# A change to a kernel

A Trainium2 kernel in Tile for eight cores. Each change is traced through the code before it is run; then its result is given, and at the end why.

## The inputs

From the reference program:

~~~python
kernel_name = 'mk_prb_d1_jaxref_r8_7e4c6c'
~~~

The reference program's inputs, by name, type and shape, before any split over the cores:

~~~text
L0_attn_hidden_states: bfloat16 [4, 1024, 128]
L0_attn_Wq: bfloat16 [1024, 128]
L0_attn_Wk: bfloat16 [1024, 128]
L0_attn_Wv: bfloat16 [1024, 128]
L0_attn_Wa: bfloat16 [16, 128]
L0_attn_ba: bfloat16 [16]
L0_attn_Wb: bfloat16 [16, 128]
L0_attn_bb: bfloat16 [16]
L0_attn_conv_q_w: bfloat16 [1024, 1, 4]
L0_attn_conv_q_b: bfloat16 [1024]
L0_attn_conv_k_w: bfloat16 [1024, 1, 4]
L0_attn_conv_k_b: bfloat16 [1024]
L0_attn_conv_v_w: bfloat16 [1024, 1, 4]
L0_attn_conv_v_b: bfloat16 [1024]
L0_attn_Wg: bfloat16 [1024, 128]
L0_attn_bg: bfloat16 [1024]
L0_attn_Wo: bfloat16 [128, 1024]
L0_ffn_gate_w: bfloat16 [128, 8]
L0_ffn_gate_b: bfloat16 [8]
L0_ffn_w1: bfloat16 [8, 128, 512]
L0_ffn_b1: bfloat16 [8, 512]
L0_ffn_w2: bfloat16 [8, 512, 128]
L0_ffn_b2: bfloat16 [8, 128]
~~~

## The kernel

This version passes the check below. Parts that the changes do not touch are left out, as marked.

~~~python
from concourse import mybir
import concourse.bass as bass
from concourse.kernels.custom_comms.mesh import tile_mesh_allgather_device
F32 = mybir.dt.float32
BF = mybir.dt.bfloat16
ALU = mybir.AluOpType
ACTF = mybir.ActivationFunctionType
AX = mybir.AxisListType
GROUP = [list(range(8))]
NEG = -30000.0
def input_shard_spec():
    b = ("core_a", "core_b")
# ... lines 13 to 24 left out
def bc(ap, shape):
    return ap.to_broadcast(shape)
def kernel(tc, ins, outs):
# ... lines 28 to 31 left out
    NT = 8
# ... lines 33 to 35 left out
    with st:
        P = lambda name, bufs=1: st.enter_context(tc.sbuf_pool(name=name, bufs=bufs))
        cst = P("cst")
        per = P("per")
        wk = P("wk", 2)
        w1p = P("w1p", 1)
        dr = st.enter_context(tc.tile_pool(name="dr", bufs=1, space=bass.MemoryType.DRAM))
        ps = st.enter_context(tc.psum_pool(name="ps", bufs=1))
        NB = {"n": 3, "s": 3, "g": 2}
# ... lines 45 to 51 stand in the diff
        cw = {}
        for n in ("k", "v", "q"):
            cw[n] = per.tile([128, 4, 4], BF, name="cw" + n)
            (nc.scalar if n == "k" else nc.gpsimd).dma_start(out=cw[n][:], in_=A[f"conv_{n}_w"].rearrange("(t p) o k -> p t (o k)", p=128))
        for n in ("k", "v", "q", "g"):
            wraw[n] = wrawt[:, "kvqg".index(n)]
            eng = nc.sync if n in "vg" else nc.scalar
            eng.dma_start(out=wraw[n], in_=A["W" + n].rearrange("(t p) d -> p t d", p=128))
        ones = cst.tile([128, 512], BF, name="ones")
        V.memset(ones[:], 1.0)
        ident = cst.tile([128, 128], BF, name="ident")
        G.affine_select(ident[:], ones[:, 0:128], pattern=[[-1, 128]], compare_op=ALU.is_equal, fill=0.0, base=0, channel_multiplier=1)
# ... lines 64 to 71 left out
        G.memset(brow[:], 0.0)
# ... lines 73 to 86 left out
        G.memset(mb2[:], 0.0)
# ... lines 88 to 94 left out
        G.memset(blk[:], 0.0)
        G.memset(blk[0:64, 0:64], 1.0)
        G.memset(blk[64:128, 64:128], 1.0)
        tri = cst.tile([128, 128], BF, name="tri")
# ... lines 99 to 105 left out
        def tab(cls, bi):
            if act["cls"] != cls:
                act["prev"], act["cur"], act["cls"] = act["cur"], [], cls
            for p in act["prev"]:
                tc.add_manual_dep(bi.ins, p.ins.name, mybir.DependencyInfo(mybir.DependencyClass.NoSync, mybir.DependencyReason.DATA), reason="act table phase")
            act["cur"].append(bi)
            return bi
        gates = {}
        def gate(key, bi):
            if key in gates:
                tc.add_manual_dep(bi.ins, gates[key].ins.name, mybir.DependencyInfo(mybir.DependencyClass.NoSync, mybir.DependencyReason.DATA), reason="order on one engine")
            return bi
        def rsqrt(dst, src, shape, nm):
            y = wk.tile(shape, F32, name="rs_y" + nm, bufs=1)
            t = wk.tile(shape, F32, name="rs_t" + nm, bufs=1)
            V.tensor_scalar(y[:].bitcast(mybir.dt.int32), src.bitcast(mybir.dt.int32), -0.5, 1597463007.0, ALU.mult, ALU.add)
            for it in range(2):
                V.tensor_tensor(t[:], y[:], y[:], ALU.mult)
                V.tensor_tensor(t[:], t[:], src, ALU.mult)
                V.tensor_scalar(t[:], t[:], -0.5, 1.5, ALU.mult, ALU.add)
                V.tensor_tensor(dst if it == 1 else y[:], y[:], t[:], ALU.mult)
# ... lines 127 to 130 left out
        mv = per.tile([128, NT, 2], F32, name="mv")
# ... lines 132 to 138 left out
        xn = per.tile([128, NT, 128], BF, name="xn", tag="xn")
        xnT = per.tile([128, 3 + 1024], BF, name="xnT")
        V.memset(xnT[:, 0:3], 0.0)
        xT = per.tile([128, 1024], BF, name="xT", tag="xn")
        for hf in range(2):
# ... lines 144 to 166 left out
        la = per.tile([128, NT, 8], BF, name="la")
        V.tensor_scalar(la[:], sp[:, :, 0:8], -1.0, None, ALU.mult)
        WTt = per.tile([128, 3, 4, 4, 128], BF, name="WTt", tag="wtt")
        WT = {}
        def wprep(n):
            WT[n] = WTt[:, "kvq".index(n)]
            for ct in range(4):
                dg = wk.tile([128, 4, 128], BF, name="dg", tag="KG", bufs=4)
                V.tensor_tensor(dg[:], bc(ident[:, None, :], [128, 4, 128]), bc(cw[n][:, ct, :, None], [128, 4, 128]), ALU.mult)
                pw = psum([128, 4, 128], F32, "n")
                T.matmul(pw[:], lhsT=wraw[n][:, ct, :], rhs=dg[:], start=True, stop=True)
                if n == "v" and ct % 2:
                    V.tensor_copy(WT[n][:, :, ct, :], pw[:])
                else:
                    S.copy(WT[n][:, :, ct, :], pw[:])
        wprep("k")
        wprep("v")
        bcol = per.tile([128, 2, 4], F32, name="bcol")
        G.tensor_copy(bcol[:], bcol_b[:])
        mb1 = per.tile([128, 4, 4], F32, name="mb1")
        G.tensor_copy(mb1[:], mb1b[:])
        pg = psum([128, 2, 64], F32, "g")
        T.matmul(pg[:, 0, :], lhsT=tri[:], rhs=la[:].rearrange("p n h -> p (n h)"), start=True, stop=True)
        T.matmul(pg[:, 1, :], lhsT=strl[:], rhs=la[:].rearrange("p n h -> p (n h)"), start=True, stop=True)
        gam = per.tile([128, 2, NT, 8], F32, name="gam")
        tab("e1", S.activation(gam[:].rearrange("p a n h -> p a (n h)"), pg[:], ACTF.Exp))
        sqb = per.tile([128, NT, 8], F32, name="sqb")
        tab("e1", S.activation(sqb[:], sp[:, :, 8:16], ACTF.Exp, scale=-0.5))
        Kr = per.tile([128, NT, 512], BF, name="Kr")
        Vr = per.tile([128, NT, 512], BF, name="Vr")
        KQT = per.tile([128, 2, 4, 1024], BF, name="KQT")
        GT = per.tile([128, 4, 1024], BF, name="GT", tag="gt")
        yg = GT
        Krv = Kr[:].rearrange("p n (h d) -> p n h d", h=8)
        Vrv = Vr[:].rearrange("p n (h d) -> p n h d", h=8)
        ss = per.tile([128, NT, 8], F32, name="ss")
        rho = per.tile([128, NT, 8], F32, name="rho")
# ... lines 204 to 210 left out
        X2f = [per.tile([128, 8, 128], BF, name=f"X2f{i}") for i in range(2)]
        WKTp = [per.tile([128, 2, 4, 128], BF, name=f"WKTp{i}") for i in range(3)]
        TT2f = [per.tile([128, 8, 128], BF, name=f"TT2f{i}") for i in range(3)]
# ... lines 214 to 220 stand in the diff
            return f"t{bof[n]}" if n == b[0] else f"x{b[0]}"
        def first(key, bi, done):
# ... lines 223 to 265 stand in the diff
        def sumsq(which, n, sq):
            pq = psum([128, 8, 64], F32, "gs"[1 - which])
# ... lines 268 to 278 stand in the diff
            for i in range(2):
                pe = psum([128, 512], F32, "g")
                T.matmul(pe[:], lhsT=strl[:], rhs=le[:, i * 4:i * 4 + 4, :], start=True, stop=False)
                T.matmul(pe[:], lhsT=ident[:], rhs=negm[:], start=False, stop=True)
                tab(cls, S.activation(E[:, i * 4:i * 4 + 4, :].rearrange("p a b -> p (a b)"), pe[:], ACTF.Exp))
            yield
        def prepG(n, cls):
            lx = wk.tile([128, 8, 64], BF, name="lx", bufs=1)
            gates[f"lx{n}"] = G.tensor_copy(lx[:], bc(la[:, n, :, None], [128, 8, 64]))
            pb = psum([128, 4, 128], F32, "g")
            for hp in range(4):
                T.matmul(pb[:, hp, :], lhsT=lx[:, 2 * hp:2 * hp + 2, :].rearrange("p r d -> p (r d)"), rhs=tri[:], start=True, stop=True)
            GBs[n] = wk.tile([128, 4, 128], BF, name="GB", tag="GB", bufs=4)
            tab(cls, S.activation(GBs[n][:], pb[:], ACTF.Exp))
            yield
        def prepA(n, tg):
            t0 = n * 128
            g0 = (n % 4) * 8
            E = Es[n]
            b = bof[n]
            pt = psum([128, 4, 128], BF, tg)
            for hp in range(4):
                T.transpose(pt[:, hp, :], Kr[:, n, hp * 128:hp * 128 + 128], ident[:])
            S.copy(KQT[:, 0, :, t0:t0 + 128], pt[:])
            yield
            for par in range(2):
# ... lines 305 to 321 stand in the diff
            g0 = (n % 4) * 8
            E, PT = Es[n], PTs[n // 4]
            for par in range(2):
                rows = slice(par * 64, par * 64 + 64)
                pm = psum([128, 4, 128], F32, tg)
                for hp in range(4):
                    T.matmul(pm[:, hp, :], lhsT=KQT[rows, 0, hp, t0:t0 + 128], rhs=KQT[rows, 1, hp, t0:t0 + 128], start=True, stop=True)
                S.copy(PT[:, g0 + par:g0 + 8:2, :], pm[:])
# ... lines 330 to 336 stand in the diff
            yield
            KG = wk.tile([128, 8, 64], BF, name="KG", tag="KG", bufs=4)
            Kt = wk.tile([128, 8, 64], BF, name="Kt", bufs=4)
            tl[n] = (KG, Kt)
# ... lines 341 to 346 stand in the diff
            cpt = cpts[b]
            Ad = wk.tile([128, 33, 32], BF, name="Ad", tag="AT", bufs=1)
            V.transpose(Ad[:, 0:32, :], cpt[:].rearrange("p g t -> p t g"))
            yield
            Td = wk.tile([128, 33, 32], BF, name="Td", bufs=1)
            Tf = Td[:].rearrange("p a b -> p (a b)")
            G.memset(Td[:], 0.0)
            G.memset(Tf[:, 0:1024:33], 1.0)
            def diag16(t):
                return t[:].rearrange("p a b -> p (a b)").rearrange("p (b x) -> p b x", b=2)[:, :, 0:512].rearrange("p b (t s) -> p b t s", s=32)
            Tv, Av = diag16(Td), diag16(Ad)
            for r in range(15):
                m, w = 15 - r, r + 1
                tmp = wk.tile([128, 2, 15, 16], BF, name="tmp", bufs=2)
                V.tensor_tensor(tmp[:, :, 0:m, 0:w], bc(Av[:, :, r + 1:16, r:r + 1], [128, 2, m, w]), bc(Tv[:, :, r:r + 1, 0:w], [128, 2, m, w]), ALU.mult)
                V.tensor_tensor(Tv[:, :, r + 1:16, 0:w], Tv[:, :, r + 1:16, 0:w], tmp[:, :, 0:m, 0:w], ALU.subtract)
                if r % 2:
                    yield
            Tc = wk.tile([128, 32, 32], BF, name="Tc", tag="cT", bufs=1)
            TTc = wk.tile([128, 32, 32], BF, name="TTc", tag="AT", bufs=1)
# ... lines 367 to 373 stand in the diff
                gates[f"t{b}"] = V.tensor_copy(TTe[r, gs, c0:c0 + 32], TTc[r, gs, :])
            for r, c0, c1 in qs:
                (S.copy if c1 else G.tensor_copy)(TTec[r, gs, c1:c1 + 32], TTc[r, gs, :])
            yield
        def newton(n):
            g0 = (n % 4) * 8
            Xc = wk.tile([128, 8, 64], BF, name="Xc", bufs=2)
            T1 = wk.tile([128, 8, 64], BF, name="T1c", bufs=2)
            TT1 = wk.tile([128, 8, 64], BF, name="TT1c", bufs=2)
            X, X2, TT2 = Xf[n % 2], X2f[n % 2], TT2f[n % 3]
# ... lines 384 to 388 left out
            i2 = bc(ident2[:, None, :], [128, 8, 64])
            a, tec, ttec, tte = AIT[:, g0:g0 + 8], Tec[:, g0:g0 + 8], TTec[:, g0:g0 + 8], TTe[:, g0:g0 + 8]
            lo, hi = slice(0, 64), slice(64, 128)
            pp = mm(a, tec)
            V.tensor_tensor(Xc[:], i2, pp[:], ALU.subtract)
            yield
            for q in (lo, hi):
                G.tensor_copy(X[q, :, q], Xc[q])
            pp = mm(tte, Xc)
            S.copy(T1[:], pp[:])
            yield
            pp = mm(a, T1)
            for q in (lo, hi):
                gates[f"x{n}"] = V.tensor_tensor(X2[q, :, q], bc(ident2[q, None, :], [64, 8, 64]), pp[q], ALU.subtract)
            pp = mm(X, ttec)
            S.copy(TT1[:], pp[:])
            yield
            pp = mm(X2, TT1)
            for q in (lo, hi):
                S.copy(TT2[q, :, q], pp[q])
            yield
            pw = psum([128, 4, 128], F32, "n")
            KG = tl[n][0]
            for par in range(2):
                for hp in range(4):
                    T.matmul(pw[par * 64:par * 64 + 64, hp, :], lhsT=KG[:, 2 * hp + par, :], rhs=TT2[:, 2 * hp + par, :], start=(hp == 0), stop=True, skip_group_check=True)
            WKT = WKTp[n % 3]
            for cp in range(2):
                q = slice(cp * 64, cp * 64 + 64)
                S.activation(WKT[:, cp, :, q], pw[:, :, q], ACTF.Copy, scale=-1.0)
            W2[n] = (WKT, TT2)
            yield
        def pair(ap):
            return ap.rearrange("p (h r) d -> p h (r d)", r=2)
        def scan(n):
            WKT, TT2 = W2[n]
            Kt, GB, PT = tl[n][1], GBs[n], PTs[n // 4]
            g0 = (n % 4) * 8
            t0 = n * 128
            U = wk.tile([128, 8, 64], BF, name="U", bufs=2)
            pu = psum([128, 8, 64], F32, "s")
            for h in range(8):
                T.matmul(pu[:, h, :], lhsT=TT2[:, h, :], rhs=Vrv[:, n, h, :], start=(h == 0), stop=False, skip_group_check=True)
            po = None
            first = True
            for cp in range(2):
                c = 2 * n + cp
                H0, H1 = Hbs[c % NH], Hbs[(c + 1) % NH]
# ... lines 437 to 443 stand in the diff
                yield
                if c < 15:
                    ph = psum([128, 4, 128], F32, "s")
                    for hp in range(4):
                        T.matmul(ph[:, hp, :], lhsT=dgm[:, hp, :], rhs=H0[:, hp, :], start=(hp == 0), stop=False, skip_group_check=True)
                    for hp in range(4):
                        T.matmul(ph[:, hp, :], lhsT=pair(Kt[rows])[:, hp], rhs=pair(U[rows])[:, hp], start=False, stop=True, skip_group_check=True)
                    V.tensor_tensor(H1[:], ph[:], bc(blk[:, None, :], [128, 4, 128]), ALU.mult)
                if po is None:
                    po = psum([128, 4, 128], F32, "s")
                for hp in range(4):
                    T.matmul(po[:, hp, cp * 64:cp * 64 + 64], lhsT=H0[:, hp, :], rhs=KQT[:, 0, hp, t0 + cp * 64:t0 + cp * 64 + 64], start=first, stop=False, skip_group_check=True)
                    first = False
                yield
            usq = wk.tile([128, 8, 64], BF, name="usq", bufs=1)
            S.activation(usq[:], pu[:], ACTF.Square)
            for hp in range(4):
                for par in range(2):
                    T.matmul(po[par * 64:par * 64 + 64, hp, :], lhsT=U[:, 2 * hp + par, :], rhs=PT[:, g0 + 2 * hp + par, :], start=False, stop=True, skip_group_check=True)
            V.tensor_tensor(yg[:, :, t0:t0 + 128], po[:], GT[:, :, t0:t0 + 128], ALU.mult)
            sumsq(0, n, usq)
            yield
        def sequential():
            for ct in range(4):
                for hf in range(2):
                    pq = psum([128, 512], F32, "g")
                    T.matmul(pq[:], lhsT=WgT[:, ct, :], rhs=xnT[:, 3 + hf * 512:3 + hf * 512 + 512], start=True, stop=True)
                    S.activation(GT[:, ct, hf * 512:hf * 512 + 512], pq[:], ACTF.Silu, bias=bcol[:, 1, ct:ct + 1])
# ... lines 472 to 474 left out
            aa = wk.tile([128, NT, 8], F32, name="aa", tag="sxy", bufs=1)
            S.activation(aa[:], sp[:, :, 0:8], ACTF.Exp, scale=-1.0)
            nc.sync.dma_start(out=ad[:, :].rearrange("(n p) h -> p n h", p=128), in_=aa[:])
            VT = KQT[:, 0]
            for n in range(NT):
                pt = psum([128, 4, 128], BF, "g")
                for hp in range(4):
                    T.transpose(pt[:, hp, :], KQT[:, 1, hp, n * 128:n * 128 + 128], ident[:])
                qs = wk.tile([128, 512], BF, name="qs", tag="ksq")
                V.tensor_copy(qs[:], pt[:].rearrange("p a b -> p (a b)"))
                nc.sync.dma_start(out=qd[n * 128:n * 128 + 128, :], in_=qs[:])
                nc.sync.dma_start(out=kd[n * 128:n * 128 + 128, :], in_=Kr[:, n, :])
                pt = psum([128, 4, 128], BF, "g")
                for hp in range(4):
                    T.transpose(pt[:, hp, :], Vr[:, n, hp * 128:hp * 128 + 128], ident[:])
# ... lines 490 to 493 left out
            with tc.For_i(0, 1024, 1) as t:
                kq = wk.tile([128, 2, 4, 64], BF, name="kq", tag="ksq")
                ab = wk.tile([128, 4], F32, name="ab", tag="ab", bufs=1)
                uu = wk.tile([128, 3, 4], F32, name="uu", tag="uu", bufs=1)
                for par in range(2):
                    r = slice(par * 64, par * 64 + 64)
                    for j, d in enumerate((kd, qd)):
                        nc.sync.dma_start(out=kq[r, j], in_=bc(d[bass.ds(t, 1), :].rearrange("o (h r d) -> o r h d", r=2, d=64)[:, par], [64, 4, 64]))
                    nc.sync.dma_start(out=ab[r, :], in_=bc(ad[bass.ds(t, 1), :].rearrange("o (h r) -> o r h", r=2)[:, par], [64, 4]))
                V.tensor_tensor(w, st_, kq[:, 0], ALU.mult)
                V.tensor_reduce(uu[:, 0], w, AX.X, ALU.add)
                V.tensor_tensor(uu[:, 0], uu[:, 0], ab[:], ALU.mult)
                V.tensor_tensor(uu[:, 1], VT[:, :, bass.ds(t, 1)].rearrange("p h o -> p (h o)"), uu[:, 0], ALU.subtract)
                V.tensor_tensor(st_, st_, bc(ab[:, :, None], [128, 4, 64]), ALU.mult)
                V.tensor_tensor(w, kq[:, 0], bc(uu[:, 1, :, None], [128, 4, 64]), ALU.mult)
                V.tensor_tensor(st_, st_, w, ALU.add)
                V.tensor_scalar(st_, st_, -5.0, 5.0, ALU.max, ALU.min)
                V.tensor_tensor(w, st_, kq[:, 1], ALU.mult)
                V.tensor_reduce(uu[:, 2], w, AX.X, ALU.add)
                V.tensor_tensor(yg[:, :, bass.ds(t, 1)], uu[:, 2, :, None], GT[:, :, bass.ds(t, 1)], ALU.mult)
        def drive(*gs):
            gs = [g if isinstance(g, tuple) else (g, 1) for g in gs]
            while gs:
                keep_ = []
                for g, k in gs:
                    alive = True
                    for _ in range(k):
                        if next(g, g) is g:
                            alive = False
                            break
                    if alive:
                        keep_.append((g, k))
                gs = keep_
        def pri(off, g):
            g = g() if callable(g) else g
            while True:
                with tc.high_priority(off):
                    if next(g, g) is g:
                        return
                yield
        def chain(*gs):
            for g in gs:
                yield from (g() if callable(g) else g)
        def both(n):
            gs = [newton(n), prepL(n)]
            while gs:
                gs = [g for g in gs if next(g, g) is not g]
                yield
# ... lines 542 to 549 stand in the diff
        utri = cst.tile([128, 128], BF, name="utri")
        G.affine_select(utri[:], ones[:, 0:128], pattern=[[1, 128]], compare_op=ALU.is_ge, fill=0.0, base=0, channel_multiplier=-1)
        srow = cst.tile([128, 2, 128], F32, name="srow")
        for i in range(2):
            G.affine_select(srow[:, i, :], ones[:, 0:128], pattern=[[0, 128]], compare_op=ALU.is_equal, fill=0.0, base=-(i * 64 + 63), channel_multiplier=1)
        ctab = cst.tile([128, 8, 10], F32, name="ctab")
        G.memset(ctab[:], 0.0)
        for b in range(1, 4):
            for r in range(0, 2 * b, 2):
                G.memset(ctab[:, 2 * b:2 * b + 2, r:r + 1], 1.0)
        for p in range(8):
# ... lines 561 to 568 stand in the diff
        for ct in range(4):
            T.transpose(pt[:, ct, :], wraw["g"][:, ct, :], ident[:])
            T.transpose(pt[:, 4 + ct, :], wo[:, ct, :], ident[:])
        V.tensor_copy(WgT[:], pt[:, 0:4, :])
# ... lines 573 to 575 left out
        for hf in range(2):
            pt = psum([128, 4, 128], BF, "s")
            for n4 in range(4):
                T.transpose(pt[:, n4, :], x[:, hf * 4 + n4, :], ident[:])
            gates["xT"] = V.tensor_copy(xT[:, hf * 512:hf * 512 + 512], pt[:].rearrange("p a b -> p (a b)"))
# ... lines 581 to 588 stand in the diff
                pf = psum([128, 512], F32, tg)
                T.matmul(pf[:], lhsT=mw1[:, e, f * 128:(f + 1) * 128], rhs=xnT[:, 3 + hf * 512:3 + hf * 512 + 512], start=True, stop=True)
                S.activation(hT[:, f, :], pf[:], ACTF.Relu, bias=mb1[:, e, f:f + 1])
                if f == 1:
                    yield
            yield
            po = psum([128, 4, 128], F32, tg)
            for t4 in range(4):
                for f in range(4):
                    T.matmul(po[:, t4, :], lhsT=hT[:, f, t4 * 128:(t4 + 1) * 128], rhs=mw2[:, e, f, :], start=(f == 0 and t4 == 0), stop=(f == 3), skip_group_check=True)
            for t4 in range(4):
                n = hf * 4 + t4
                V.scalar_tensor_tensor(acc[:, n, :], po[:, t4, :], wl[:, n, e:e + 1], acc[:, n, :], ALU.mult, ALU.add)
            yield
        def outproj(dst, n0, nn):
            po = psum([128, 4, 128], F32, "g")
            first = True
            for t4 in range(nn):
                n = n0 + t4
                T.matmul(po[:, t4, :], lhsT=wlT[:, n, :], rhs=mb2[:], start=first, stop=False, skip_group_check=True)
                first = False
                for hp in range(4):
                    T.matmul(po[:, t4, :], lhsT=yg[:, hp, n * 128:(n + 1) * 128], rhs=WoT[:, hp, :], start=False, stop=(hp == 3), skip_group_check=True)
            V.tensor_tensor(dst, po[:, 0:nn, :], acc[:, n0:n0 + nn, :], ALU.add)
        def exchange(part, every):
            tile_mesh_allgather_device(tc, every[:], part[:].rearrange("p n d -> p (n d)"), "R p f -> S p R f", replica_groups=GROUP)
        def finish(every, n0, nn):
            ev = every[:].rearrange("p (b h) (n d) -> p b h n d", h=2, d=128)
            for b in range(0, 4, 2):
                V.tensor_tensor(res[:, b:b + 2, n0:n0 + nn], ev[:, b:b + 2, 0], ev[:, b:b + 2, 1], ALU.add)
                for b_ in (b, b + 1):
                    (nc.sync, nc.scalar)[b_ % 2].dma_start(out=out[b_, n0 * 128:(n0 + nn) * 128].rearrange("(n p) d -> p n d", p=128), in_=res[:, b_, n0:n0 + nn])
        def routing():
            plg = psum([128, NT, 8], F32, "s")
            for n in range(NT):
                T.matmul(plg[:, n, :], lhsT=xT[:, n * 128:(n + 1) * 128], rhs=gw[:], start=(n == 0), stop=True, skip_group_check=True)
            pcs = psum([128, 2, 8], F32, "s")
# ... lines 626 to 635 stand in the diff
            mx = per.tile([128, NT, 8], F32, name="mx")
            for n in range(NT):
                V.max(mx[:, n, :], lg[:, n, :])
            sel = per.tile([128, NT, 8], BF, name="sel")
            V.tensor_tensor(sel[:], lg[:], bc(mx[:, :, 1:2], [128, NT, 8]), ALU.is_ge)
            pr = psum([128, NT + 1, 8], F32, "s")
            T.matmul(pr[:, 0:NT, :], lhsT=utri[:], rhs=sel[:], start=True, stop=False, skip_group_check=True)
            for m in range(NT):
                T.matmul(pr[:, m + 1:NT + 1, :], lhsT=ones[:, 0:128], rhs=bc(sel[:, m:m + 1, :], [128, NT - m, 8]), start=False, stop=(m == NT - 1), skip_group_check=True)
# ... lines 645 to 648 left out
            call = per.tile([128, 8, 8], F32, name="call")
            tile_mesh_allgather_device(tc, call[:], cnt[:], "R p f -> S p R f", replica_groups=GROUP)
            pre = wk.tile([128, 8, 8], F32, name="pre")
            V.tensor_tensor(pre[:], call[:], bc(csel[:, 0:8, None], [128, 8, 8]), ALU.mult)
            pfx = wk.tile([128, 8], F32, name="pfx")
            V.tensor_reduce(pfx[:], pre[:].rearrange("p r e -> p e r"), AX.X, ALU.add)
            V.tensor_tensor(rk[:, 0:NT, :], rk[:, 0:NT, :], bc(pfx[:, None, :], [128, NT, 8]), ALU.add)
            keep = wk.tile([128, NT, 8], F32, name="keep")
            V.tensor_scalar(keep[:], rk[:, 0:NT, :], 640.0, None, ALU.is_le)
# ... lines 658 to 667 stand in the diff
            V.tensor_tensor(ex[:], ex[:], bc(den[:, :, None], [128, NT, 8]), ALU.mult)
            wl2 = wk.tile([128, NT, 4], F32, name="wl2")
            V.tensor_scalar(wl[:], ex[:, :, 0:4], csel[:, 8:9], None, ALU.mult)
            V.tensor_scalar(wl2[:], ex[:, :, 4:8], csel[:, 9:10], None, ALU.mult)
            V.tensor_tensor(wl[:], wl[:], wl2[:], ALU.add)
            wlb = per.tile([128, NT, 4], BF, name="wlb")
            V.tensor_copy(wlb[:], wl[:])
            pt = psum([4, NT, 128], BF, "s")
            for n in range(NT):
# ... lines 677 to 699 stand in the diff
        evx = per.tile([128, 4096], BF, name="evx", tag="tte")
        ev1 = evx[:, 0:3072].rearrange("p (r f) -> p r f", r=8)
        ev2 = evx[:, 3072:4096].rearrange("p (r f) -> p r f", r=8)
        def send(part, ev, n0, nn):
            outproj(part[:], n0, nn)
            exchange(part, ev)
        def recv(ev, n0, nn):
            finish(ev, n0, nn)
# ... lines 708 to 714 stand in the diff
        recv(ev1, 4, 3)
        recv(ev2, 7, 1)
        pse = psum([128, 2, 128], F32, "g")
        pga = psum([128, 2, 64], F32, "g")
# ... lines 719 to 721 left out
        gend = wk.tile([128, 2, 8, 17], F32, name="gend", bufs=1)
        xend = wk.tile([128, 2, 8, 17], F32, name="xend", bufs=1)
        car = wk.tile([128, 2, 8, 17], F32, name="car", bufs=1)
# ... lines 725 to 730 left out
        V.tensor_tensor_scan(car[:].rearrange("p a h c -> p (a h c)"), gend[:].rearrange("p a h c -> p (a h c)"), xend[:].rearrange("p a h c -> p (a h c)"), 0.0, ALU.mult, ALU.add)
        sxy = wk.tile([128, 2, NT, 8], F32, name="sxy", bufs=1)
        for i in range(2):
            r = slice(i * 64, i * 64 + 64)
            for a in range(2):
                V.tensor_tensor(sxy[r, a], car[r, a, :, i:16:2].rearrange("p h n -> p n h"), gam[r, 0], ALU.mult)
        V.tensor_tensor(sxy[:], sxy[:], xy[:], ALU.add)
        okt = wk.tile([128, NT * 8], F32, name="okt", bufs=1)
        V.tensor_tensor(okt[:], sxy[:, 0].rearrange("p n h -> p (n h)"), sxy[:, 1].rearrange("p n h -> p (n h)"), ALU.mult)
        V.tensor_scalar(okt[:], okt[:], 4.95 * 4.95, None, ALU.is_le)
        okm = per.tile([128, 8], BF, name="okm", bufs=1)
        V.tensor_reduce(okm[:], okt[:].rearrange("p (n h) -> p h n", h=8), AX.X, ALU.min)
        okall = per.tile([128, 8, 8], BF, name="okall")
        tile_mesh_allgather_device(tc, okall[:], okm[:], "R p f -> S p R f", replica_groups=GROUP)
        okc = wk.tile([1, 1], F32, name="okc", bufs=1)
        pok = psum([1, 64], F32, "g")
        T.matmul(pok[:], lhsT=ones[:, 0:1], rhs=okall[:].rearrange("p a b -> p (a b)"), start=True, stop=True)
        V.tensor_reduce(okc[:], pok[:], AX.X, ALU.add)
        oki = wk.tile([1, 1], mybir.dt.int32, name="oki", bufs=1)
        V.tensor_copy(oki[:], okc[:])
        nok = nc.values_load(oki[0:1, 0:1], min_val=0, max_val=8192)
        with tc.If(nok < 8192):
            sequential()
            for a_ in ((part0, ev0, 0, 4), (part1, ev1, 4, 3), (part2, ev2, 7, 1)):
                send(*a_)
                recv(*a_[1:])
~~~

## The check

Each version is built for the chip and then run in the instruction-level simulator with its race detector on. The run must end, and the outputs must be finite and agree with the reference within bounds. A version can fail by a data race, a semaphore race, a deadlock, NaN or inf, wrong values, a read of memory that it has not written, or a refusal by the build. The simulator fills memory that was never written with NaN and refuses most reads of bytes that still belong to an earlier tile. Tile gives a tile its slot at its first write; tiles of one tag take their slots in the order in which the code first writes them, while other ready work may be reordered; a deadlock over slots is found when the kernel is built.

## Change 1, to the kernel above

~~~diff
--- before.py
+++ after.py
@@ -45,7 +45,7 @@
         def psum(shape, dt=F32, tag="g"):
             return ps.tile(shape, dt, name="ps_" + tag, tag=tag, bufs=NB[tag])
         V, S, G, T = nc.vector, nc.scalar, nc.gpsimd, nc.tensor
-        x = per.tile([128, NT, 128], BF, name="x")
+        x = per.tile([128, NT, 128], BF, name="x", tag="x")
         nc.sync.dma_start(out=x[:], in_=A["hidden_states"][0].rearrange("(n p) d -> p n d", p=128))
         wrawt = per.tile([128, 4, 4, 128], BF, name="wrawt", tag="wraw")
         wraw = {}
@@ -214,7 +214,7 @@
         AIT = per.tile([128, 32, 128], BF, name="AIT")
         PTs = [per.tile([128, 32, 128], BF, name="PT0", tag="pt0"), None]
         Es, GBs, tl, W2, cpts = {}, {}, {}, {}, {}
-        BATCH = ((0, 1), (2, 3, 4, 5), (6, 7))
+        BATCH = ((0, 1), (2, 3), (4, 5, 6, 7))
         bof = {n: i for i, b in enumerate(BATCH) for n in b}
         def lkey(n):
             b = BATCH[bof[n]]
@@ -223,43 +223,47 @@
             if not done:
                 gate(key, bi)
             return True
-        def proj_kv(n, tg="n"):
+        def proj_kv(n, tg="n", cls="s1"):
             d = n < 2
             for j, w in enumerate(("k", "v")):
                 pk = psum([128, 512], F32, tg)
                 for k in range(4):
-                    d = first("pk", T.matmul(pk[:], lhsT=xnT[:, n * 128 + k:n * 128 + k + 128], rhs=WT[w][:, k, :, :], start=(k == 0), stop=False), d)
+                    d = first("pk1", T.matmul(pk[:], lhsT=xnT[:, n * 128 + k:n * 128 + k + 128], rhs=WT[w][:, k, :, :], start=(k == 0), stop=False), d)
                 T.matmul(pk[:], lhsT=ones[:, 0:128], rhs=brow[:, j, :], start=False, stop=True)
-                tab("s0", S.activation((Kr, Vr)[j][:, n, :], pk[:], ACTF.Silu))
+                tab(cls, S.activation((Kr, Vr)[j][:, n, :], pk[:], ACTF.Silu))
                 yield
         def proj_q(hf, tg="n"):
             d = False
             for ct in range(4):
                 pq = psum([128, 512], F32, tg)
                 for k in range(4):
-                    d = first("pk", T.matmul(pq[:], lhsT=WT["q"][:, k, ct, :], rhs=xnT[:, hf * 512 + k:hf * 512 + k + 512], start=(k == 0), stop=(k == 3)), d)
-                tab("s0", S.activation(KQT[:, 1, ct, hf * 512:hf * 512 + 512], pq[:], ACTF.Silu, bias=bcol[:, 0, ct:ct + 1]))
+                    d = first("pk1", T.matmul(pq[:], lhsT=WT["q"][:, k, ct, :], rhs=xnT[:, hf * 512 + k:hf * 512 + k + 512], start=(k == 0), stop=(k == 3)), d)
+                tab("s1", S.activation(KQT[:, 1, ct, hf * 512:hf * 512 + 512], pq[:], ACTF.Silu, bias=bcol[:, 0, ct:ct + 1]))
                 yield
         def proj_g(tg="n"):
             d = False
             for ct in range(4):
                 for hf in range(2):
                     pq = psum([128, 512], F32, tg)
-                    d = first("pk", T.matmul(pq[:], lhsT=WgT[:, ct, :], rhs=xnT[:, 3 + hf * 512:3 + hf * 512 + 512], start=True, stop=True), d)
-                    tab("s0", S.activation(GT[:, ct, hf * 512:hf * 512 + 512], pq[:], ACTF.Silu, bias=bcol[:, 1, ct:ct + 1]))
+                    d = first("pk1", T.matmul(pq[:], lhsT=WgT[:, ct, :], rhs=xnT[:, 3 + hf * 512:3 + hf * 512 + 512], start=True, stop=True), d)
+                    tab("s1", S.activation(GT[:, ct, hf * 512:hf * 512 + 512], pq[:], ACTF.Silu, bias=bcol[:, 1, ct:ct + 1]))
                     yield
         def ssq(n):
-            key = ("none", "none", "t0", "t0", "t0", "t0", "x1", "x1")[n]
-            ksq = wk.tile([128, 512], BF, name="ksq")
-            if n < 4:
-                S.activation(ksq[:], Kr[:, n], ACTF.Square)
-            else:
-                G.tensor_tensor(ksq[:], Kr[:, n], Kr[:, n], ALU.mult)
-            gate(key, V.tensor_reduce(ss[:, n], ksq[:].rearrange("p (h d) -> p h d", h=8), AX.X, ALU.add))
-            V.tensor_scalar(ss[:, n], ss[:, n], 1e-24, None, ALU.max)
-            rsqrt(rho[:, n], ss[:, n], [128, 8], "k")
-            V.tensor_tensor(rho[:, n], rho[:, n], sqb[:, n], ALU.mult)
-            scale(V, Krv[:, n], Krv[:, n], rho[:, n])
+            eng = G if 2 <= n < 6 else V
+            two = slice(n, n + 2)
+            for m in (n, n + 1):
+                ksq = wk.tile([128, 512], BF, name="ksq")
+                if n < 4:
+                    S.activation(ksq[:], Kr[:, m], ACTF.Square)
+                else:
+                    G.tensor_tensor(ksq[:], Kr[:, m], Kr[:, m], ALU.mult)
+                (V.tensor_reduce(ss[:, m], ksq[:].rearrange("p (h d) -> p h d", h=8), AX.X, ALU.add))
+                yield
+            V.tensor_scalar(ss[:, two], ss[:, two], 1e-24, None, ALU.max)
+            rsqrt(rho[:, two], ss[:, two], [128, 2, 8], "k")
+            V.tensor_tensor(rho[:, two], rho[:, two], sqb[:, two], ALU.mult)
+            for m in (n, n + 1):
+                scale(eng, Krv[:, m], Krv[:, m], rho[:, m])
             yield
         def scale(eng, dst, src, sc):
             return eng.tensor_tensor(dst, src, bc(sc[:, :, None], [128, 8, 64]), ALU.mult)
@@ -268,11 +272,16 @@
             for h in range(8):
                 T.matmul(pq[:, h, :], lhsT=Es[n][:, h, :], rhs=sq[:, h, :], start=(h == 0), stop=True, skip_group_check=True)
             V.tensor_reduce(xy[:, which, n, :], pq[:], AX.X, ALU.max)
+        les = {}
+        def prepEl(n):
+            les[n] = le = wk.tile([128, 8, 128], BF, name="le", bufs=2)
+            gates[f"le{n}"] = (V if n in (1, 3, 5) else G).tensor_tensor(le[:], bc(tri[:, None, :], [128, 8, 128]), bc(la[:, n, :, None], [128, 8, 128]), ALU.mult)
         def prepE(n, cls):
-            le = wk.tile([128, 8, 128], BF, name="le", bufs=2)
-            gates[f"le{n}"] = (V if n in (1, 3) else G).tensor_tensor(le[:], bc(tri[:, None, :], [128, 8, 128]), bc(la[:, n, :, None], [128, 8, 128]), ALU.mult)
+            if n not in les:
+                prepEl(n)
+            le = les[n]
             if n in (4, 5):
-                E = wtb[:, 32 + (n - 4) * 8:40 + (n - 4) * 8, :]
+                E = per.tile([128, 8, 128], BF, name=f"E{n}", tag=("x", "xn")[n - 4])
             else:
                 E = wk.tile([128, 8, 128], BF, name="E", bufs=4)
             Es[n] = E
@@ -305,17 +314,17 @@
                 rows = slice(par * 64, par * 64 + 64)
                 pm = psum([128, 4, 128], F32, tg)
                 for hp in range(4):
-                    gates["pk" if n < 2 else "pk1"] = T.matmul(pm[:, hp, :], lhsT=KQT[rows, 0, hp, t0:t0 + 128], rhs=KQT[rows, 0, hp, t0:t0 + 128], start=True, stop=True)
+                    gates[f"pk{n}"] = T.matmul(pm[:, hp, :], lhsT=KQT[rows, 0, hp, t0:t0 + 128], rhs=KQT[rows, 0, hp, t0:t0 + 128], start=True, stop=True)
                 V.tensor_tensor(AIT[:, g0 + par:g0 + 8:2, :], pm[:], E[:, par:8:2, :], ALU.mult)
                 yield
             if n == BATCH[b][0]:
                 cpts[b] = wk.tile([128, 32, 32], BF, name="cpt", tag="cT", bufs=1)
-                if b != 1:
-                    G.memset(cpts[b][:, 16 - 8 * b:32 - 8 * b, :], 0.0)
+                if b < 2:
+                    G.memset(cpts[b][:, 16 - 16 * b:32 - 16 * b, :], 0.0)
             for q in range(4):
                 r = slice(q * 32, q * 32 + 32)
-                V.tensor_copy(cpts[b][r, g0:g0 + 8, :], AIT[r, g0:g0 + 8, q * 32:q * 32 + 32])
-            G.affine_select(AIT[:, g0:g0 + 8, :], AIT[:, g0:g0 + 8, :], pattern=[[0, 8], [-1, 128]], compare_op=ALU.not_equal, fill=1.0, base=0, channel_multiplier=1)
+                gates[f"cp{n}"] = V.tensor_copy(cpts[b][r, g0:g0 + 8, :], AIT[r, g0:g0 + 8, q * 32:q * 32 + 32])
+            gates[f"as{n}"] = G.affine_select(AIT[:, g0:g0 + 8, :], AIT[:, g0:g0 + 8, :], pattern=[[0, 8], [-1, 128]], compare_op=ALU.not_equal, fill=1.0, base=0, channel_multiplier=1)
             yield
         def prepP(n, tg):
             t0 = n * 128
@@ -330,7 +339,6 @@
                 G.tensor_tensor(PT[:, g0 + par:g0 + 8:2, :], PT[:, g0 + par:g0 + 8:2, :], E[:, par:8:2, :], ALU.mult)
                 yield
         def prepL(n):
-            t0 = n * 128
             ksq = wk.tile([128, 8, 64], BF, name="ksq")
             gate(lkey(n), V.tensor_tensor(ksq[:], Krv[:, n], Krv[:, n], ALU.mult))
             sumsq(1, n, ksq)
@@ -341,6 +349,9 @@
             scale(G, KG[:], Krv[:, n], gam[:, 0, n])
             gate(lkey(n), scale(V, Vrv[:, n], Vrv[:, n], sqb[:, n]))
             scale(G, Kt[:], Krv[:, n], gam[:, 1, n])
+            yield
+        def prepM(n):
+            t0 = n * 128
             gate(lkey(n), V.tensor_tensor(KQT[:, 0, :, t0:t0 + 128], KQT[:, 1, :, t0:t0 + 128], GBs[n][:], ALU.mult))
             yield
         def t16(b):
@@ -367,7 +378,7 @@
             V.transpose(Tc[:].rearrange("p g s -> p s g"), Td[:, 0:32, :].rearrange("p t s -> p s t"))
             V.transpose(TTc[:].rearrange("p g t -> p t g"), Td[:, 0:32, :])
             qs = [(slice(q * 32, q * 32 + 32), q * 32, (q % 2) * 32) for q in range(4)]
-            gs = (slice(0, 16), slice(0, 32), slice(16, 32))[b]
+            gs = (slice(0, 16), slice(16, 32), slice(0, 32))[b]
             for r, c0, c1 in qs:
                 V.tensor_copy(Tec[r, gs, c1:c1 + 32], Tc[r, gs, :])
             for r, c0, c1 in qs:
@@ -437,7 +448,7 @@
                 rows = slice(cp * 64, cp * 64 + 64)
                 if c < 15:
                     dgm = wk.tile([128, 4, 128], BF, name="dgm", bufs=3)
-                    gate("lx3", G.tensor_tensor(dgm[:], bc(ident[:, None, :], [128, 4, 128]), bc(GB[:, :, cp * 64 + 63:cp * 64 + 64], [128, 4, 128]), ALU.mult))
+                    gate("as1", G.tensor_tensor(dgm[:], bc(ident[:, None, :], [128, 4, 128]), bc(GB[:, :, cp * 64 + 63:cp * 64 + 64], [128, 4, 128]), ALU.mult))
                 for hp in range(4):
                     T.matmul(pair(pu)[:, hp, :], lhsT=WKT[:, cp, hp, :], rhs=H0[:, hp, :], start=False, stop=True, skip_group_check=True)
                 S.copy(U[rows, :, :], pu[rows, :, :])
@@ -542,8 +553,9 @@
         def call(f, *a):
             f(*a)
             yield
-        drive(chain(*[g(n, "e1") for n in range(4) for g in (prepE, prepG)]))
-        wprep("q")
+        drive(chain(prepE(0, "e1"), prepE(1, "e1")))
+        for n in (2, 3):
+            prepEl(n)
         ident2 = cst.tile([128, 64], F32, name="ident2")
         for q in (0, 64):
             G.tensor_scalar(ident2[q:q + 64, :], ident[q:q + 64, q:q + 64], 2.0, None, ALU.mult)
@@ -561,8 +573,7 @@
             G.memset(ctab[:, p:p + 1, 8 + p % 2:9 + p % 2], 1.0)
         G.memset(Hbs[0][:], 0.0)
         for tz in [TTe, Tec, TTec] + Xf + X2f + TT2f + WKTp:
-            gate("lx3", G.memset(tz[:].bitcast(F32), 0.0))
-        kv = [proj_kv(n) for n in range(4)]
+            gate("le2", G.memset(tz[:].bitcast(F32), 0.0))
         WgT = per.tile([128, 4, 128], BF, name="WgT")
         WoT = per.tile([128, 4, 128], BF, name="WoT")
         pt = psum([128, 8, 128], BF, "s")
@@ -581,8 +592,6 @@
         wl = per.tile([128, NT, 4], F32, name="wl")
         wlT = per.tile([128, NT, 128], BF, name="wlT")
         gate("le1", V.memset(wlT[:], 0.0))
-        acc = per.tile([128, NT, 128], F32, name="acc", tag="wraw")
-        gate("le3", V.tensor_scalar(acc[:], x[:], 0.5, None, ALU.mult))
         def moe(hf, e, tg="n"):
             hT = wk.tile([128, 4, 512], BF, name="hT", bufs=1)
             for f in range(4):
@@ -626,10 +635,10 @@
             T.matmul(pcs[:, 0, :], lhsT=ones[:, 0:128], rhs=gw[:], start=True, stop=True, skip_group_check=True)
             T.matmul(pcs[:, 1, :], lhsT=ones[0:1, 0:128], rhs=gb[:], start=False, stop=True, skip_group_check=True)
             csb = wk.tile([128, 2, 8], F32, name="csb")
-            gate("le3", V.tensor_copy(csb[:], pcs[:]))
+            gate("le1", V.tensor_copy(csb[:], pcs[:]))
             lg = per.tile([128, NT, 8], F32, name="lg")
             t8 = wk.tile([128, NT, 8], F32, name="t8")
-            gate("le3", V.tensor_tensor(t8[:], bc(mv[:, :, 0:1], [128, NT, 8]), bc(csb[:, 0:1, :], [128, NT, 8]), ALU.mult))
+            gate("le1", V.tensor_tensor(t8[:], bc(mv[:, :, 0:1], [128, NT, 8]), bc(csb[:, 0:1, :], [128, NT, 8]), ALU.mult))
             V.tensor_tensor(lg[:], plg[:], t8[:], ALU.subtract)
             V.tensor_tensor(lg[:], lg[:], bc(rstd[:, :, None], [128, NT, 8]), ALU.mult)
             V.tensor_tensor(lg[:], lg[:], bc(csb[:, 1:2, :], [128, NT, 8]), ALU.add)
@@ -658,10 +667,10 @@
             V.tensor_tensor(keep[:], keep[:], sel[:], ALU.mult)
             ex = wk.tile([128, NT, 8], F32, name="ex")
             V.tensor_tensor(ex[:], lg[:], bc(mx[:, :, 0:1], [128, NT, 8]), ALU.subtract)
-            tab("e1", S.activation(ex[:], ex[:], ACTF.Exp))
+            tab("e1b", S.activation(ex[:], ex[:], ACTF.Exp))
             den = wk.tile([128, NT], F32, name="den")
             V.tensor_tensor(den[:], mx[:, :, 1], mx[:, :, 0], ALU.subtract)
-            tab("e1", S.activation(den[:], den[:], ACTF.Exp))
+            tab("e1b", S.activation(den[:], den[:], ACTF.Exp))
             V.tensor_scalar(den[:], den[:], 1.0, None, ALU.add)
             V.reciprocal(den[:], den[:])
             V.tensor_tensor(ex[:], ex[:], keep[:], ALU.mult)
@@ -677,23 +686,29 @@
                 T.transpose(pt[:, n, :], wlb[:, n, :], ident[:])
             V.tensor_copy(wlT[0:4], pt[:])
             yield
+        drive(chain(proj_kv(0, cls="s0"), proj_kv(1, cls="s0")))
+        drive(pri(300, chain(ssq(0), prepA(0, "g"), prepA(1, "g"))))
+        drive(pri(1000, t16(0)))
         drive(routing())
-        drive(chain(kv[0], ssq(0), kv[1], ssq(1), prepA(0, "g"), prepA(1, "g")))
-        drive(pri(1000, t16(0)))
-        drive(pri(-600, chain(kv[2], ssq(2), kv[3], ssq(3), proj_q(0), proj_kv(4, "s"), ssq(4), proj_kv(5, "s"), ssq(5), prepP(0, "g"), prepP(1, "g"), proj_q(1, "s"), proj_kv(6, "s"), proj_kv(7, "s"), proj_g("s"))))
-        wtb = per.tile([128, 48, 128], BF, name="wtb", tag="wtt")
+        drive(chain(prepE(2, "e1b"), prepE(3, "e1b"), *[prepG(n, "e1b") for n in range(4)]))
+        wprep("q")
+        drive(chain(proj_kv(2), proj_kv(3), ssq(2), proj_q(0)))
+        acc = per.tile([128, NT, 128], F32, name="acc", tag="wraw")
+        gate("cp1", V.tensor_scalar(acc[:], x[:], 0.5, None, ALU.mult))
+        drive(chain(pri(1000, both(0)), both(1)), (chain(prepA(2, "g"), prepA(3, "g")), 2))
+        drive(pri(1000, t16(1)))
+        drive(chain(prepP(0, "s"), prepP(1, "s"), prepM(0), prepM(1)))
+        drive(pri(-600, chain(proj_kv(4, "n"), proj_kv(5, "n"), ssq(4), proj_kv(6, "n"), proj_kv(7, "n"), ssq(6), proj_q(1, "n"), proj_g("n"))))
+        drive(chain(lambda: scan(0), lambda: scan(1)), chain(prepP(2, "g"), prepP(3, "g")))
+        wtb = per.tile([128, 32, 128], BF, name="wtb", tag="wtt")
         PTs[1] = wtb[:, 0:32, :]
-        drive(pri(1000, both(0)))
-        drive(chain(both(1)), (chain(prepA(2, "g"), prepA(3, "g"), prepE(4, "e2"), prepE(5, "e2"), prepA(4, "g"), prepA(5, "g")), 2))
-        drive(pri(1000, t16(1)))
-        drive(chain(lambda: scan(0), lambda: scan(1)), chain(*[prepP(n, "g") for n in range(2, 6)]))
-        drive(pri(-1500, chain(ssq(6), ssq(7), prepE(6, "e2"), prepG(4, "e2"), prepE(7, "e2"), prepG(5, "e2"), moe(0, 0, "n"), moe(0, 1, "n"))))
-        drive(pri(1000, both(2)))
+        drive(pri(1000, chain(both(2), prepM(2))))
         part0 = per.tile([128, 4, 128], BF, name="part0")
-        drive(chain(*[(lambda n=n: scan(n)) for n in range(2, 6)]),
-              (chain(both(3), prepA(6, "g"), prepA(7, "g"), both(4), pri(1000, t16(2)), prepG(6, "e2"), both(5), prepG(7, "e2"), prepP(6, "g"), prepP(7, "g")), 4))
-        drive(pri(-1000, chain(moe(0, 2), moe(0, 3), call(lambda: outproj(part0[:], 0, 4)), *[moe(1, e) for e in range(4)])))
-        drive(pri(1000, both(6)))
+        drive(chain(*[(lambda n=n: scan(n)) for n in range(2, 4)]),
+              (chain(both(3), prepM(3), *[g for n in range(4, 8) for g in (prepE(n, "e2"), prepA(n, "g"))], pri(1000, t16(2))), 3))
+        drive(chain(*[prepG(n, "e2") for n in range(4, 8)], *[prepP(n, "g") for n in range(4, 8)]))
+        drive(pri(-1000, chain(moe(0, 0), moe(0, 1), moe(0, 2), moe(0, 3), call(lambda: outproj(part0[:], 0, 4)), *[moe(1, e) for e in range(4)])))
+        drive(pri(1000, chain(both(4), prepM(4))))
         part1 = per.tile([128, 3, 128], BF, name="part1")
         part2 = per.tile([128, 1, 128], BF, name="part2")
         ev0 = per.tile([128, 8, 512], BF, name="ev0", tag="pt0")
@@ -708,7 +723,9 @@
         def early():
             exchange(part0, ev0)
             yield
-        drive(chain(lambda: scan(6)), chain(both(7)), chain(early()))
+        drive(chain(*[(lambda n=n: scan(n)) for n in range(4, 7)]),
+              (chain(*[g for n in range(5, 8) for g in (both(n), prepM(n))]), 2),
+              chain(early()))
         res = per.tile([128, 4, NT, 128], BF, name="res", tag="mw")
         drive((lambda: scan(7))(), call(send, part1, ev1, 4, 3), call(recv, ev0, 0, 4))
         send(part2, ev2, 7, 1)
~~~

### Trace

1. Hunks in order.
- `x` gets `tag="x"`.
- `BATCH` becomes (0,1),(2,3),(4,5,6,7).
- The projections gate on `"pk1"`, and `proj_kv` takes `cls`. `ssq` handles two blocks.
- `prepEl` is split from `prepE`, with `les`. E4 and E5 move from `wtb` to tags "x" and "xn".
- `prepA` renames gates `pk{n}`, adds `cp{n}` and `as{n}`, and changes the `cpt` memset.
- `prepM` is split from `prepL`. `gs` in `t16` is changed, and `dgm` gates on `as1`.
- Early `prepG` and `wprep("q")` move later. Memsets gate on `le2`. `acc` moves, routing takes class `e1b`, and the whole drive order is rewritten. `wtb` shrinks to 32 rows.

2. Tag "x". `per.tile([128, 8, 128], BF, name=f"E{n}", tag=("x", "xn")[n - 4])` has the size of `x` and `xn`, 2048 bytes per partition. Is anything still to read `x` or `xT` once E4 and E5 are written? The last printed readers of `x` are the transposes into `xT` and `V.tensor_scalar(acc[:], x[:], 0.5, ...)`. The reader of `xT` is `routing`, driven long before. E4 and E5 are written in the drive of scans 2 and 3, later than all of these. The order within tag "xn" is xn, xT, E5, and each earlier tile's printed uses precede the next first write.

3. Batches. For n=0,1, g0 is 0 and 8, and the memset covers `16:32`. For n=2,3, g0 is 16 and 24, and the memset covers `0:16`. For n=4..7, g0 is 0, 8, 16, 24, which is all 32 groups, so no memset is needed. `gs = (slice(0, 16), slice(16, 32), slice(0, 32))[b]` matches these groups. Every `cpt` byte is written before `V.transpose(Ad[:, 0:32, :], ...)`.

4. Tag "cT" with one slot: the order is cpt0, Tc0, cpt1, Tc1, cpt2, Tc2. `t16(0)` is driven before `prepA(2)`, `t16(1)` before `prepA(4)`, and `t16(2)` stands after `prepA(7)` in its chain. No tile is needed after its successor's first write.

5. `AIT`, `Tec`, `TTec` and `TTe` are reused modulo 4. Can `prepA(6)` overwrite groups 16:24 before `newton(2)` has read them? `both(2)` is driven to its end earlier. `both(3)` heads the chain that holds prepA 4..7 and `t16(2)`, so all reads by blocks 0..3 are written first in the code, and Tile orders write after read. `t16(1)` writes 16:32, which `newton(0)` and `newton(1)` do not use.

6. `ssq(n)`: `two = slice(n, n + 2)`. Calls are 0, 2, 4 and 6, each after both `proj_kv` of its pair. `rsqrt(rho[:, two], ss[:, two], [128, 2, 8], "k")` has matching [128,2,8] operands, and `sqb[:, two]` likewise. `eng` is V, G, G, V. The GpSimd multiply works on SBUF only, which the Trainium skill's PSUM page allows, since the bar is on PSUM operands. Normalisation precedes `prepA` of the pair in every drive.

7. `le` with two slots. prepE(0) and prepE(1) consume le0 and le1. Then `prepEl(2)` and `prepEl(3)` hold both slots until prepE(2) and prepE(3). Is another `le` written in between? `t16(0)` and `routing` write none, and le4 comes only in the drive of scans 2 and 3. `if n not in les` stops a second write.

8. Gates. `le1` is on V (n=1) and orders V work; `le2` is on G and orders G memsets. `cp1` is V for V, `as1` G for G, and `pk1` T for T. `lkey` gives t0, x0, t1, x2, t2, x4, x4, x4. All keys are recorded earlier, because each `t16` is finished before the first `both` of its batch, and `both(0)`, `both(2)` and `both(4)` are finished before `both(1)`, `both(3)` and `both(5)`. `gate` takes the latest recorded instruction, which always stands earlier in the code, so no edge points forward. The printed `tab` phases run e1, s0, e1b, s1, e2 without a return to an earlier name. Each phase depends only on earlier code.

9. `KQT[:, 0]` holds k transposed until `prepM` replaces it with q times the gate. Does `prepP(n)` always come first? For 0 and 1, `chain(prepP(0, "s"), prepP(1, "s"), prepM(0), prepM(1))`. For 2 and 3, prepP stands in the drive of scans 0 and 1, before `both(2), prepM(2)`. For 4..7, a whole drive of prepP precedes `prepM(4)`. `proj_q(0)` precedes the first of these and `proj_q(1)` precedes prepP(4). `prepM` reads `GBs[n]`, and prepG 0..3 and 4..7 are driven earlier.

10. The last large drive: scans 4..6 at one step per round, against both/prepM of 5..7 at two. A scan has two yields per `cp` and one at the end, five in all, so scan(5) starts in round 6 and scan(6) in round 11. `newton` has five yields, so `both` has six, and with `prepM` a block takes seven. Block 5 takes steps 1..7 (rounds 1 to 4), block 6 steps 8..14 (to round 7), and block 7 steps 15..21 (to round 11). `W2[5]` and q of block 5 exist by round 4; block 6 is complete by round 7, before round 11.

11. Does `newton(7)` clobber `TT2f[1]`, which scan(4) reads? `S.copy(TT2[q, :, q], pp[q])` is step 18, round 9, and scan(4) has written its last read in round 5. `newton(6)` writes `TT2f[0]` at step 11, and scan(3) is in an earlier drive. In the drive of scans 2 and 3 at factor 3, block 3 finishes by round 3 and scan(3) begins in round 6. `newton(3)` overwrites buffers of scan(0), already driven.

12. Other rotations.
- `Kt`, four slots: Kt4..Kt7 follow scans 0..3.
- `GB`: the same, since prepG 4..7 stands after scan(3).
- `E`, four slots: E6 and E7 come after scans 0 and 1 have read E0 and E1 in `sumsq(0, n, usq)`.
- `KG`: the dg tiles of `wprep("q")` precede KG0.

13. PSUM tag "s" has three slots. A scan holds `pu` and `po` and rotates `ph`; after `usq` reads `pu`, `pq` comes. The companions of the scans ask for "g" in the printed calls, and `pw` is "n". prepP(0) and prepP(1) on "s" are ended before scan(0). Two held slots and one moving one do not lock.

14. Replaced tiles. `acc` (tag "wraw") stands after `wprep("q")` and the `wraw["g"]` transposes. `wtb` (tag "wtt") stands after proj_kv 7 and `proj_q(1)`, and `PTs[1]` is set before prepP(4). `ev0` (tag "pt0") is first written in `early`, after scan(3). `evx` is first written after `both(7)`, and `res` after every `moe`. `outproj(part0[:], 0, 4)` follows scans 0..3 and moe(0, 0..3). No tag grows; only the small `rs_` tiles do, by 32 bytes each.

15. Removed names: `kv` and gates `lx3`, `le3`, `pk` have no printed user left that depends on them. Lines 472 to 474 and 490 to 493 are left out and are not judged.

16. Weighing. No fault was met. The riskiest access is E5 on the bytes of `xT`, closed by `drive(routing())` standing ahead of `prepE(5, "e2")`. Next comes `newton(7)` on `TT2f[1]`, closed by the step count of 10 and 11. The forecast is a pass, with some chance left for left-out lines and for slot order under the new priorities.

Verdict before the run: it passes the check (chance of passing: 80 in 100).

### Result

The version passed the check.

## Why change 1 passed

A near version read memory that it had not written, or went out of bounds:

~~~text
concourse.bass_interp.WorkerFailure: Worker process crashed during simulation: 1 (exit code 1), 2 (exit code 1), 3 (exit code 1), 4 (exit code 1), 5 (exit code 1), 6 (exit code 1), 7 (exit code 1), 8 (exit code 1)
Worker 1 raised RuntimeError: Attempt to read data for sbuf tensor GT_324 (id: 57) accessed memory that's uninitialized
(The other workers' errors are in this exception's `raised`, and on stderr.)
~~~

From that version to this one:

~~~diff
--- before.py
+++ after.py
@@ -699,6 +699,6 @@
         drive(pri(1000, t16(1)))
         drive(chain(prepP(0, "s"), prepP(1, "s"), prepM(0), prepM(1)))
+        drive(pri(-600, chain(proj_kv(4, "n"), proj_kv(5, "n"), ssq(4), proj_kv(6, "n"), proj_kv(7, "n"), ssq(6), proj_q(1, "n"), proj_g("n"))))
         drive(chain(lambda: scan(0), lambda: scan(1)), chain(prepP(2, "g"), prepP(3, "g")))
-        drive(pri(-300, chain(proj_kv(4, "n"), proj_kv(5, "n"), ssq(4), proj_kv(6, "n"), proj_kv(7, "n"), ssq(6), proj_q(1, "n"), proj_g("n"))))
         wtb = per.tile([128, 32, 128], BF, name="wtb", tag="wtt")
         PTs[1] = wtb[:, 0:32, :]
~~~

The tightest place is the moved drive that ends in `proj_g("n")`. `proj_g` fills all of `GT`: four values of `ct`, two halves of 512 columns. `scan(n)` then reads it in `V.tensor_tensor(yg[:, :, t0:t0 + 128], po[:], GT[:, :, t0:t0 + 128], ALU.mult)`, and `yg = GT` makes that an in-place update.

So `proj_g` must be written in the code before `scan(0)`. The line `drive(pri(-600, chain(proj_kv(4, "n"), ..., proj_q(1, "n"), proj_g("n"))))` stands before `drive(chain(lambda: scan(0), lambda: scan(1)), ...)`, and each drive runs its generators to the end before the next begins. A negative priority may delay the projections, but the read is still recorded after the write and waits for it.

The near version put that drive, with -300, after scans 0 and 1. Its message, that `GT_324` "accessed memory that's uninitialized", fits this: the first printed reader of `GT`, the multiply in `scan(0)`, then stood ahead of `proj_g`, and no printed line writes `GT` earlier. A read traced before its writer has no dependency on it. That rule follows from the code order and the message. A later `proj_g` would also have overwritten the products in `yg`; that effect is not run.

The other reuses hold as well: `routing` reads `xT` before E5 takes its bytes, and `prepP` reads k from `KQT[:, 0]` before `prepM` replaces it.

On a chip. No chip run of this version is shown, and a pass in the simulator leaves that open.

The trace in hindsight. The forecast was right, but no step asked who writes `GT` before `scan(0)`, the place where the near version broke. Steps 9 and 14 order other products of the same drive, `proj_q` and `proj_kv`, and step 16 ranks E5 on `xT` first.

Step 11 is false in "scan(4) has written its last read in round 5": scan's only matmuls on `TT2` stand before its first yield, so round 1. Its conclusion stands, since `newton(7)` writes in round 9. Other counts hold: five yields in `scan`, seven steps per block.

Step 13 rested partly on left-out lines, because the tag used by `mm` is not printed. The pass settles, for the simulator, the doubt about the left-out lines that were run and about slot order under the new priorities.

To carry over. When a change reorders drives of projections and scans, list every tensor a scan reads, gates such as `GT` included, and check that its producer is written in the code before that read, in an earlier drive or ahead of it in the same one; with an in-place alias like `yg = GT`, a late producer would also overwrite results.
